# A change to a kernel

A Trainium2 kernel in Tile for eight cores. Each change is traced through the code before it is run; then its result is given, and at the end why.

## The inputs

From the reference program:

~~~python
kernel_name = 'mk_xattn_ffn_d1_seqx_r8_928edb'
~~~

The reference program's inputs, by name, type and shape, before any split over the cores:

~~~text
x: bfloat16 [4, 256, 512]
ctx_4096: bfloat16 [4, 1601, 512]
L0_xattn_Wq: bfloat16 [512, 512]
L0_xattn_Wk: bfloat16 [512, 128]
L0_xattn_Wv: bfloat16 [512, 128]
L0_xattn_Wo: bfloat16 [512, 512]
L0_ffn_gate_w: bfloat16 [16, 512]
L0_ffn_u: bfloat16 [896, 512]
L0_ffn_g: bfloat16 [896, 512]
L0_ffn_d: bfloat16 [512, 896]
~~~

## The kernel

This version passes the check below.

~~~python
import numpy as np
import ml_dtypes
from contextlib import ExitStack
from concourse import mybir
BF = mybir.dt.bfloat16
F32 = mybir.dt.float32
I32 = mybir.dt.int32
ACT = mybir.ActivationFunctionType
ALU = mybir.AluOpType
AX = mybir.AxisListType
NK = 1601
NT = 13
NF = 12
PK, LK = 4, 6
NQ = 64
NCH = 2
def input_shard_spec():
    return {
        "x": (("core_a", "core_b"), "hbm", None),
        "ctx_4096": (("core_a", "core_b"), None, None),
    }
def kernel(tc, ins, outs):
    nc = tc.nc
    x = ins["x"][0]
    ctx = ins["ctx_4096"][0]
    Wq, Wk, Wv, Wo = (ins["L0_xattn_" + n] for n in ("Wq", "Wk", "Wv", "Wo"))
    gw, uw, gg, dw = (ins["L0_ffn_" + n] for n in ("gate_w", "u", "g", "d"))
    out = outs[0]
    ev = np.arange(128)
    mask_np = np.stack([((ev // 16) % n == j) * (1.0 if n == 8 else 0.25) for n in (2, 4, 8) for j in range(n)]
                       + [(ev // 32) % 2 == j for j in range(2)], 1).astype(np.float32)
    sel_np = np.zeros((16, 896), np.float32)
    for e in range(16):
        sel_np[e, e * 56:(e + 1) * 56] = 0.25
    bf = ml_dtypes.bfloat16
    mask_d = nc.inline_tensor(mask_np, name="c_mask")
    ident_d = nc.inline_tensor(np.eye(128, dtype=np.float32).astype(bf), name="c_ident")
    identf_d = nc.inline_tensor(np.concatenate(
        [np.eye(128, dtype=np.float32)], 1), name="c_identf")
    sel_d = nc.inline_tensor(sel_np.astype(bf), name="c_sel")
    PE, ACTE, DVE = mybir.EngineType.PE, mybir.EngineType.Activation, mybir.EngineType.DVE
    with ExitStack() as es:
        cp = es.enter_context(tc.sbuf_pool(name="const", bufs=1))
        wp = es.enter_context(tc.sbuf_pool(name="work", bufs=2))
        ep = es.enter_context(tc.sbuf_pool(name="expp", bufs=4))
        pv = es.enter_context(tc.psum_pool(name="ppv", bufs=1))
        pm = es.enter_context(tc.psum_pool(name="pmi", bufs=2))
        es2 = es.enter_context(ExitStack())
        es3 = es.enter_context(ExitStack())
        ps = es2.enter_context(tc.psum_pool(name="psc", bufs=1))
        x_s = cp.tile([128, 512], BF, name="x_s")
        x_h = cp.tile([128, NCH, 256], BF, name="x_h")
        ctxT = cp.tile([128, 4, 1664], BF, name="ctxT")
        wq_s = cp.tile([128, 4, 512], BF, name="wq_s")
        wqp = cp.tile([128, 4, 4, 8, 16], BF, name="wqp")
        wk_s = cp.tile([128, 4, 128], BF, name="wk_s")
        wv_s = cp.tile([128, 4, 128], BF, name="wv_s")
        wo_s = cp.tile([128, 2, 4, 512], BF, name="wo_s")
        gT = cp.tile([128, 4, 896], BF, name="gT")
        uT = cp.tile([128, 4, 896], BF, name="uT")
        dT = cp.tile([128, 7, 512], BF, name="dT")
        gwT = cp.tile([128, 4, 16], BF, name="gwT")
        mask = cp.tile([128, 16], F32, name="mask")
        kz = cp.tile([128, 128], BF, name="kz")
        c8 = cp.tile([128, 4, 8], BF, name="c8")
        vr = cp.tile([8, 8, 32], BF, name="vr")
        vL = cp.tile([8, 8, 32], BF, name="vL")
        ident = cp.tile([128, 128], BF, name="ident")
        identf = cp.tile([128, 128], F32, name="identf")
        sel = cp.tile([16, 896], BF, name="sel")
        kT = cp.tile([128, NT * 128], BF, name="kT")
        vx = cp.tile([128, NT, 8, 32], BF, name="vx")
        RATE, CAP, FIRST = 1100, 100, 9999
        qz = {(ch, n): cp.tile([128, n, 4, NQ], BF, name=f"qz{ch}{n}") for ch, n in ((0, 2), (0, 4), (1, 2), (1, 4))}
        xn = cp.tile([128, 512], BF, name="xn")
        flags = cp.tile([128, NCH, 16], BF, name="flags")
        flags_all = cp.tile([128, 8, NCH * 16], BF, name="flags_all")
        bad = cp.tile([1, 1], I32, name="bad")
        ones = cp.tile([128, 128], BF, name="ones")
        res_s = [[cp.tile([128, 256], BF, name=f"res{c}{h}") for h in range(2)] for c in range(NCH)]
        every_s = [[cp.tile([64, 8, 256], BF, name=f"every{c}{h}") for h in range(2)] for c in range(NCH)]
        every_all = [e[:] for pair in every_s for e in pair]
        xnT = cp.tile([128, 4, 128], BF, name="xnT")
        es.enter_context(tc.manual_schedule(engines={PE, ACTE, DVE, mybir.EngineType.Pool, mybir.EngineType.SP}))
        CUT = ((0, 256), (256, 640), (640, 1152), (1152, 1600))
        nc.sync.dma_start(out=x_s[:], in_=x)
        nc.scalar.dma_start(out=wq_s[:], in_=Wq.rearrange("(c p) n -> p c n", p=128))
        nc.sync.dma_start_transpose(out=ctxT[:, :, 0:256], in_=ctx[0:256, :])
        nc.scalar.dma_start(out=wk_s[:], in_=Wk.rearrange("(c p) n -> p c n", p=128))
        nc.scalar.preload_act_table(ACT.Sqrt)
        nc.sync.dma_start(out=wv_s[:], in_=Wv.rearrange("(c p) n -> p c n", p=128))
        nc.gpsimd.dma_start(out=ident[:], in_=ident_d[:, :])
        nc.gpsimd.dma_start(out=mask[:], in_=mask_d[:, :])
        for a, b in CUT[1:]:
            nc.sync.dma_start_transpose(out=ctxT[:, :, a:b], in_=ctx[a:b, :])
        at_s = [cp.tile([128, 16, 32], BF, name=f"at{c}") for c in range(NCH)]
        warm = cp.tile([128, 512], BF, name="warm")
        nc.vector.memset(warm[:], 0.0)
        eps = cp.tile([128, 1], F32, name="eps")
        nc.vector.memset(eps[:], 1e-5)
        nc.gpsimd.memset(ones[:], 1.0)
        nc.gpsimd.memset(vx[:, :, :, 16:32], 1.0)
        nc.gpsimd.memset(kT[:, NK:], 0.0)
        nc.gpsimd.memset(kz[:], 0.0)
        nc.gpsimd.memset(vr[:, :, 16:32], 1.0)
        nc.sync.dma_start_transpose(out=gwT[:], in_=gw[:, :])
        nc.sync.dma_start_transpose(out=gT[:], in_=gg[:, :])
        nc.sync.dma_start_transpose(out=uT[:], in_=uw[:, :])
        nc.sync.dma_start_transpose(out=dT[:], in_=dw[:, :])
        cols = [0]
        pe = {"t": 0.0, "mode": None}
        act_t = [0.0]
        def cost(lhsT, out, conc):
            n, m = 1, 1
            for d in out.shape[1:]:
                n *= d
            for d in lhsT.shape[1:]:
                m *= d
            up = lambda v: 32 if v <= 32 else 64 if v <= 64 else 128
            mode = (up(lhsT.shape[0]), up(m))
            cols[0] += n * mode[0] * mode[1] // 16384
            pe["t"] += (0.109 if mode != pe["mode"] else 0.0) + max(n / 1950, 0.033) / conc
            pe["mode"] = mode
        def mm(out, lhsT, rhs, conc=1, **kw):
            cost(lhsT, out, conc)
            nc.tensor.matmul(out, lhsT, rhs, **kw)
        def tr(out, in_, idt):
            cost(in_, out, 0.5 if out.dtype == F32 else 1)
            nc.tensor.transpose(out, in_, idt)
        def clock():
            return pe["t"]
        def rsqrt(y, nv):
            a = wp.tile([128, 1], F32, name="ln_a")
            nc.vector.tensor_scalar(out=y.bitcast(I32), in0=nv.bitcast(I32), scalar1=-0.5,
                                    scalar2=float(0x5F3759DF - (1 << 22) - (1 << 30)), op0=ALU.mult, op1=ALU.add)
            for _ in range(2):
                nc.vector.scalar_tensor_tensor(out=a[:], in0=y, scalar=nv, in1=y, op0=ALU.mult, op1=ALU.mult)
                nc.vector.scalar_tensor_tensor(out=y, in0=a[:], scalar=1.5, in1=y, op0=ALU.add, op1=ALU.mult)
        def qproj(ch):
            qp = pm.tile([128, 512], F32, name="misc")
            for r in range(4):
                for c in range(4):
                    mm(qp[:, r * NQ:(r + 1) * NQ], wqp[:, c, r].rearrange("p g d -> p (g d)"),
                                     xnT[:, c, ch * NQ:(ch + 1) * NQ],
                                     start=(r == 0 and c == 0), stop=(c == 3), skip_group_check=True)
            for n in (2, 4)[:ch + 1]:
                nc.vector.tensor_tensor(
                    out=qz[ch, n][:].rearrange("p j r q -> p j (r q)"),
                    in0=qp[:, 0:256].rearrange("p (o f) -> p o f", o=1).to_broadcast([128, n, 256]),
                    in1=mask[:, n - 2:2 * n - 2].rearrange("p (j o) -> p j o", o=1).to_broadcast([128, n, 256]),
                    op=ALU.mult)
        def kproj(pool, name, a, b, eng):
            kp = pool.tile([128, 512], F32, name=name)
            for c in range(4):
                mm(kp[:, 0:b - a], wk_s[:, c, :], ctxT[:, c, a:b], start=(c == 0), stop=(c == 3))
            eng(kT[:, a:b], kp[:, 0:b - a])
        def vproj(pool, name, t0, t1):
            vp = pool.tile([128, 512], F32, name=name)
            n = min(128, NK - t0 * 128)
            for t in range(t0, t1):
                o = (t - t0) * 128
                for c in range(4):
                    mm(vp[0:n, o:o + 128], ctxT[:, c, t * 128:t * 128 + n], wv_s[:, c, :],
                                     start=(t == t0 and c == 0), stop=(c == 3), skip_group_check=True)
            nc.vector.tensor_copy(vx[0:n, t0:t1, :, 0:16],
                                  vp[0:n, 0:(t1 - t0) * 128].rearrange("p (t g d) -> p t g d", t=t1 - t0, g=8))
        wt_ = ps.tile([128, 1024], F32, name="sc2")
        for _ in range(8):
            mm(wt_[:, 0:512], warm[:, 0:128], warm[:], start=True, stop=True)
        st = wp.tile([128, 6], F32, name="ln_st")
        mv = wp.tile([128, 2], F32, name="ln_mv")
        hv = wp.tile([128, 1], F32, name="ln_v")
        y = wp.tile([128, 1], F32, name="ln_y")
        nc.vector.bn_stats(out=st[:], in_=x_s[:])
        nc.vector.bn_aggr(out=mv[:], in_=st[:])
        nc.scalar.activation(y[:], mv[:, 1:2], ACT.Sqrt, bias=eps[:])
        nc.scalar.preload_act_table(ACT.Exp)
        nc.vector.reciprocal(y[:], y[:])
        nc.vector.tensor_scalar(out=xn[:], in0=x_s[:], scalar1=mv[:, 0:1], scalar2=y[:], op0=ALU.subtract,
                                op1=ALU.mult)
        for c in range(4):
            src = wq_s[:, c, :].rearrange("p (g r d) -> p r g d", g=8, r=4)
            (nc.gpsimd if c == 3 else nc.vector).tensor_copy(wqp[:, c], src)
        with nc.allow_non_contiguous_dma(reason="one key"):
            nc.gpsimd.dma_start(out=ctxT[:, :, 1600:1601], in_=ctx[1600:1601, :].rearrange("o (c p) -> p c o", p=128))
        for h in range(2):
            nc.gpsimd.dma_start(out=x_h[h * 64:(h + 1) * 64],
                                in_=x[:, h * 256:(h + 1) * 256].rearrange("(c q) n -> q c n", q=NQ))
        nc.gpsimd.dma_start(out=identf[:], in_=identf_d[:, :])
        nc.gpsimd.dma_start(out=sel[:], in_=sel_d[:, :])
        nc.gpsimd.memset(wo_s[:], 0.0)
        for a_ in at_s:
            nc.gpsimd.memset(a_[:], 0.0)
        for b in range(2):
            for g in range(4):
                nc.gpsimd.dma_start(
                    out=wo_s[g * 32:g * 32 + 16, b],
                    in_=Wo[(b * 4 + g) * 64:(b * 4 + g + 1) * 64, :].rearrange("(r d) n -> d r n", d=16),
                )
        tp = ps.tile([128, 1536], F32, name="sc3")
        tpb = tp[:, 0:256].bitcast(BF)
        for c in range(4):
            tr(tpb[:, c * 128:(c + 1) * 128], xn[:, c * 128:(c + 1) * 128], ident[:])
        nc.vector.tensor_copy(xnT[:].rearrange("p c q -> p (c q)"), tpb)
        qproj(0)
        kproj(pv, "acc", 0, 256, nc.scalar.copy)
        def vlast():
            a = NF * 128
            for j in range(2):
                nc.gpsimd.tensor_scalar(out=qz[0, 4][:, 2 * j:2 * j + 2].rearrange("p j r q -> p (j r q)"),
                                        in0=qz[0, 2][:].rearrange("p j r q -> p (j r q)"),
                                        scalar1=mask[:, 14 + j:15 + j], scalar2=None, op0=ALU.mult)
            nc.vector.tensor_copy(c8[:], ctxT[:, :, NK - 1:NK].to_broadcast([128, 4, 8]))
            nc.vector.tensor_tensor(out=kz[:, 0:8], in0=mask[:, 6:14], in1=kT[:, NK - 1:NK].to_broadcast([128, 8]),
                                    op=ALU.mult)
            vp = pm.tile([128, 512], F32, name="misc")
            for c in range(4):
                for j in range(2):
                    mm(vp[j * 64:j * 64 + 64, 0:128], ctxT[:, c, a:a + 64], wv_s[:, c, :], conc=2,
                       start=(c == 0), stop=(c == 3), skip_group_check=True)
            for c in range(4):
                mm(vp[0:8, 128:256], c8[:, c, :], wv_s[:, c, :], start=False, stop=(c == 3), skip_group_check=True)
            nc.vector.tensor_copy(vx[:, NF, :, 0:16], vp[:, 0:128].rearrange("p (g d) -> p g d", g=8))
            nc.vector.tensor_copy(vr[:, :, 0:16], vp[0:8, 128:256].rearrange("p (g d) -> p g d", g=8))
            nc.vector.tensor_tensor(out=vL[:], in0=vr[:], op=ALU.mult,
                                    in1=ident[0:8, 0:8].rearrange("p (g o) -> p g o", o=1).to_broadcast([8, 8, 32]))
        def bg0():
            kproj(pm, "misc", 256, 640, nc.vector.tensor_copy)
            yield
            vproj(pm, "misc", 0, 2)
            yield
            for k, v in ((None, 2), (None, 3), (None, 4), ((0, 0), None), (None, None), ((640, 896), None), (None, 5),
                         ((896, 1152), None), (None, 6), (None, 7), ((1152, 1408), None), (None, 8), ((1408, NK), None),
                         (None, 9), (None, 12), (None, 10), (None, 11)):
                if k == (0, 0):
                    qproj(1)
                elif k:
                    kproj(pm, "misc", k[0], k[1], nc.vector.tensor_copy)
                elif v:
                    vproj(pm, "misc", v, v + 1) if v < NF else vlast()
                yield
        es_cc = ExitStack()
        def count_flags(fp):
            mm(fp[0:1, 256:512], ones[:, 0:1], flags_all[:].rearrange("p r k -> p (r k)"), start=True, stop=True,
               skip_group_check=True)
            tot = wp.tile([1, 1], F32, name="tot")
            nc.vector.tensor_reduce(out=tot[:], in_=fp[0:1, 256:512], axis=AX.X, op=ALU.add)
            nc.vector.tensor_scalar(out=bad[:], in0=tot[:], scalar1=float(128 * 8 * NCH * 16), scalar2=None,
                                    op0=ALU.not_equal)
        def send_flags(cc, sem):
            inc = cc.remote_dma_broadcast_einops(flags_all[:], flags[:].rearrange("p c k -> p (c k)"), remote_sem=sem,
                                                 repeat="R p f -> S p R f")
            cc.wait_inc(sem, inc, acquire=[flags_all[:]])
        def send(cc, sems, ch):
            for h in range(2):
                inc = cc.remote_dma_broadcast_einops(every_s[ch][h][:], res_s[ch][h][h * 64:h * 64 + 64, :],
                                                     remote_sem=sems[h], repeat="R p f -> S p R f")
                cc.wait_inc(sems[h], inc, acquire=[every_s[ch][h][:]])
        def store(ch, eng):
            ov = out.rearrange("b (h c q) n -> c q (b h) n", h=2, c=NCH)[ch]
            nc.sync.dma_start(out=ov[:, :, 0:256], in_=every_s[ch][0][:])
            eng.dma_start(out=ov[:, :, 256:512], in_=every_s[ch][1][:])
        late_phase = []
        def tail(ch, acc, final, check=True, other=()):
            def run(mark):
                for v in other:
                    if v == mark:
                        break
            nbank = []
            def heat(b, n):
                for _ in range(n):
                    mm(b[:, 0:512], warm[:, 0:128], warm[:], start=True, stop=True)
            def bank(keep=True):
                if not final or not keep:
                    return pm.tile([128, 512], F32, name="misc")
                if not nbank:
                    es2.close()
                    nbank.append(es3.enter_context(tc.psum_pool(name="pfin", bufs=1)))
                nbank.append(nbank[0].tile([128, 512], F32, name=f"fin{len(nbank)}"))
                return nbank[-1]
            copy2 = nc.scalar.copy if final else nc.vector.tensor_copy
            a1 = wp.tile([128, 16, 32], F32, name="a1")
            rd = wp.tile([128, 16, 1], F32, name="rd")
            aT = wp.tile([128, 16, 32], BF, name="aT")
            at = at_s[ch]
            HB = [slice(0, 8), slice(8, 16)]
            flat = lambda v: v.rearrange("p k d -> p (k d)")
            for b, k in enumerate(HB):
                nc.vector.transpose(flat(a1[:, k]), acc[:, b * 256:(b + 1) * 256])
            for k in HB:
                nc.vector.reciprocal(rd[:, k], a1[:, k, 16:17])
            xp = None
            fl = wp.tile([128, 16, 1], F32, name="fl")
            def check_sums():
                if check:
                    den = a1[:, :, 16:17]
                    nc.vector.tensor_scalar(out=fl[:], in0=den, scalar1=1e-20, scalar2=None, op0=ALU.is_ge)
                    nc.vector.scalar_tensor_tensor(out=flags[:, ch].rearrange("p (k o) -> p k o", o=1), in0=den,
                                                   scalar=1e30, in1=fl[:], op0=ALU.is_le, op1=ALU.mult)
            if final:
                xq, xp = bank(), bank()
                mm(xp[:, 0:256], ident[:], x_h[:, ch, :], start=True, stop=False, skip_group_check=True)
            for k in HB:
                nc.vector.tensor_tensor(out=at[:, k, 0:16], in0=a1[:, k, 0:16], in1=rd[:, k].to_broadcast([128, 8, 16]),
                                        op=ALU.mult)
            for k in HB:
                nc.vector.transpose(flat(aT[:, k]), flat(at[:, k]))
            check_sums()
            yield 2.2
            if final:
                late_phase.append(1)
                nc.scalar.preload_act_table(ACT.Silu)
                run("down")
                nc.scalar.preload_act_table(ACT.Sqrt)
                heat(xq, 3)
                cc = es_cc.enter_context(tc.collective(replica_groups=[list(range(8))], sems=5,
                                                    shared_outs=[flags_all[:]] + every_all))
                send_flags(cc, cc.sems[0])
            if not final:
                xp = bank()
                mm(xp[:, 0:256], ident[:], x_h[:, ch, :], start=True, stop=False, skip_group_check=True)
            for b in range(2):
                for r in range(4):
                    k = b * 8 + r * 2
                    for h in range(2):
                        mm(xp[h * 64:h * 64 + 64, 0:256], aT[:, k:k + 2].rearrange("p k d -> p (k d)"),
                           wo_s[:, b, r, h * 256:(h + 1) * 256], start=False, stop=(b == 1 and r == 3),
                           conc=2, skip_group_check=True)
                    yield 0
            x1 = xp[:, 0:256]
            st = wp.tile([128, 6], F32, name="ln_st")
            mv = wp.tile([128, 2], F32, name="ln_mv")
            hv = wp.tile([128, 1], F32, name="ln_v")
            y = wp.tile([128, 1], F32, name="ln_y")
            nc.vector.bn_stats(out=st[:], in_=x1)
            nc.vector.bn_aggr(out=mv[:], in_=st[:])
            nc.vector.scalar_tensor_tensor(out=mv[:, 1:2], in0=mv[:, 0:1], scalar=mv[:, 0:1], in1=mv[:, 1:2],
                                           op0=ALU.mult, op1=ALU.add)
            ms = wp.tile([128, 2], F32, name="ms")
            m2 = wp.tile([128, 2], F32, name="m2")
            for h in range(2):
                o_, i_ = slice(h * 64, h * 64 + 64), slice(64 - h * 64, 128 - h * 64)
                nc.vector.tensor_scalar(out=ms[o_, 0:1], in0=mv[i_, 0:1], scalar1=0.5, scalar2=None, op0=ALU.mult)
                nc.vector.tensor_scalar(out=ms[o_, 1:2], in0=mv[i_, 1:2], scalar1=0.5, scalar2=1e-5, op0=ALU.mult,
                                        op1=ALU.add)
            nc.vector.scalar_tensor_tensor(out=m2[:], in0=mv[:], scalar=0.5, in1=ms[:], op0=ALU.mult, op1=ALU.add)
            nc.vector.scalar_tensor_tensor(out=hv[:], in0=m2[:, 0:1], scalar=m2[:, 0:1], in1=m2[:, 1:2],
                                           op0=ALU.mult, op1=ALU.subtract)
            if final:
                nc.scalar.activation(y[:], hv[:], ACT.Sqrt, scale=-2.0)
                nc.scalar.preload_act_table(ACT.Silu)
                nc.vector.reciprocal(y[:], y[:])
            else:
                rsqrt(y[:], hv[:])
            x2f = wp.tile([128, 256], F32, name="x2f")
            for c in range(2):
                cs = slice(c * 128, (c + 1) * 128)
                nc.vector.tensor_scalar(out=x2f[:, cs], in0=x1[:, cs], scalar1=m2[:, 0:1], scalar2=y[:],
                                        op0=ALU.subtract, op1=ALU.mult)
            if final:
                run(None)
                send(cc, cc.sems[3:5], 0)
                store(0, nc.sync)
                heat(xq, 7)
            else:
                x1t = wp.tile([128, 256], F32, name="x1")
                nc.vector.tensor_copy(x1t[:], x1)
                x1 = x1t[:]
            yield 3.4
            x2T = wp.tile([128, 2, 2, 64], BF, name="x2T")
            x2lT = wp.tile([128, 2, 2, 64], BF, name="x2lT")
            tp = xq if final else bank()
            for c in range(2):
                tr(tp[:, c * 128:(c + 1) * 128], x2f[:, c * 128:(c + 1) * 128], identf[:, 0:128])
            v2, v2l = (w[:].rearrange("p c h q -> p (c h q)") for w in (x2T, x2lT))
            R2 = 2.0 ** 0.5
            if final:
                nc.scalar.mul(v2, tp[:, 0:256], R2)
            else:
                nc.vector.tensor_scalar(out=v2, in0=tp[:, 0:256], scalar1=R2, scalar2=None, op0=ALU.mult)
            nc.vector.scalar_tensor_tensor(out=v2l, in0=tp[:, 0:256], scalar=R2, in1=v2, op0=ALU.mult,
                                           op1=ALU.subtract)
            CH = [(0, 0), (0, 1), (1, 0), (1, 1)]
            yield 0.6
            def gu1(b, o, wt, m, fst):
                for k, (c, h) in enumerate(CH):
                    mm(b[:, o:o + 64], wt[:, h * 2 + c, m * 128:(m + 1) * 128], x2T[:, c, h, :],
                       start=fst and k == 0, stop=(k == 3), skip_group_check=True)
            def gu(b, o, wt, m0, m1, fst):
                for m in range(m0, m1):
                    gu1(b, o + (m - m0) * 64, wt, m, fst and m == m0)
            parts = ((0, 2), (2, 4), (4, 7))
            done = []
            def ffn(m0, m1):
                n = (m1 - m0) * 64
                b = bank()
                done.append((m0, m1, b[:, 0:n], b[:, n:2 * n]))
                for k, wt in enumerate((gT, uT)):
                    for m in range(m0, m1):
                        gu1(b, k * n + (m - m0) * 64, wt, m, k == 0 and m == m0)
                        yield 0
            lp = bank()
            if not final:
                first = ffn(*parts[0])
                next(first)
                yield 0
                next(first)
                yield 0
            if final:
                b1, b2 = bank(), bank()
            for j, w in enumerate((x2T, x2lT)):
                for k, (c, h) in enumerate(CH):
                    mm(lp[0:64, 0:16], w[:, c, h, :], gwT[:, h * 2 + c, :], start=(j == 0 and k == 0),
                       stop=(j == 1 and k == 3), skip_group_check=True)
                if final:
                    gu(b1, j * 192, gT, j * 3, 3 + j, j == 0)
            lg = wp.tile([64, 16], F32, name="lg")[:]
            m8 = wp.tile([64, 8], F32, name="m8")
            nm = wp.tile([64, 1], F32, name="nm")
            tt = wp.tile([64, 16], F32, name="tt")
            mk = wp.tile([64, 16], F32, name="mk")
            wb = wp.tile([64, 16], BF, name="wb")
            if final:
                lg = lp[0:64, 0:16]
            else:
                nc.vector.tensor_copy(lg, lp[0:64, 0:16])
            nc.vector.max(out=m8[:], in_=lg)
            nc.vector.tensor_scalar(out=nm[:], in0=m8[:, 0:1], scalar1=m8[:, 1:2], scalar2=-0.5, op0=ALU.add,
                                    op1=ALU.mult)
            nc.vector.tensor_scalar(out=mk[:], in0=lg, scalar1=m8[:, 1:2], scalar2=None, op0=ALU.is_ge)
            def gatew(wtp):
                wtb = wtp[0:16, 64:96].bitcast(BF)
                tr(wtb, wb[:], ident[0:64, 0:64])
                wT = wp.tile([16, 64], BF, name="wT")
                if final:
                    nc.scalar.mul(wT[:], wtb, 2.0)
                else:
                    copy2(wT[:], wtb)
                return wT
            wB = wp.tile([128, 448], BF, name="wB")
            def gateb(wT):
                wbp = bank(False)
                for m in range(7):
                    mm(wbp[:, m * 64:(m + 1) * 64], sel[:, m * 128:(m + 1) * 128], wT[:],
                                     start=(m == 0), stop=True, skip_group_check=True)
                if final:
                    return wbp
                nc.vector.tensor_copy(wB[:, 0:128], wbp[:, 0:128])
                nc.vector.tensor_copy(wB[:, 128:448], wbp[:, 128:448])
                return wB
            def gate():
                nc.scalar.activation(tt[:], lg, ACT.Tanh, bias=nm[:])
                act_t[0] += 0.2
                nc.vector.scalar_tensor_tensor(out=wb[:], in0=tt[:], scalar=1.0, in1=mk[:], op0=ALU.add, op1=ALU.mult)
            hT = wp.tile([128, 7, 64], BF, name="hT")
            halves = ((0, 4), (4, 7))
            if final:
                gate()
                gu(b2, 256, gT, 4, 7, True)
                gu(b2, 0, uT, 0, 4, False)
                gu(b1, 256, uT, 4, 7, False)
                wT = gatew(lp)
                wB = gateb(wT)
                heat(xq, 2)
                gub = [(b1[:, 0:256], b2[:, 0:256]), (b2[:, 256:448], b1[:, 256:448])]
            th_ = {}
            def act_late(m0, m1, g_, u_):
                n = (m1 - m0) * 64
                sg = wp.tile([128, 256], F32, name="sg")
                us = wp.tile([128, 256], F32, name="us")
                nc.scalar.activation(sg[:, 0:n], g_, ACT.Silu)
                nc.scalar.mul(us[:, 0:n], u_, 2.0)
                nc.gpsimd.tensor_tensor(out=us[:, 0:n], in0=us[:, 0:n], in1=wB[:, m0 * 64:m1 * 64], op=ALU.mult)
                nc.gpsimd.tensor_tensor(out=hT[:, m0:m1].rearrange("p m q -> p (m q)"), in0=sg[:, 0:n],
                                        in1=us[:, 0:n], op=ALU.mult)
            def act1(m0, m1, g_, u_):
                n = (m1 - m0) * 64
                th = th_[m0] = wp.tile([128, 256], F32, name="th")
                if final:
                    nc.scalar.activation(th[:, 0:n], g_, ACT.Silu)
                else:
                    nc.scalar.activation(th[:, 0:n], g_, ACT.Tanh, scale=0.5)
                    act_t[0] += 0.047 + n / 1200
                    nc.vector.scalar_tensor_tensor(out=th[:, 0:n], in0=th[:, 0:n], scalar=1.0, in1=g_,
                                                   op0=ALU.add, op1=ALU.mult)
            def act2(m0, m1, g_, u_):
                n = (m1 - m0) * 64
                th = th_[m0]
                uw_ = wp.tile([128, 256], F32, name="uw")
                hm = hT[:, m0:m1].rearrange("p m q -> p (m q)")
                wm = wB[:, m0 * 64:m1 * 64]
                if final:
                    nc.vector.tensor_tensor(out=uw_[:, 0:n], in0=th[:, 0:n], in1=u_, op=ALU.mult)
                    nc.vector.tensor_tensor(out=hm, in0=uw_[:, 0:n], in1=wm, op=ALU.mult)
                else:
                    nc.vector.tensor_tensor(out=uw_[:, 0:n], in0=u_, in1=wm, op=ALU.mult)
                    nc.vector.tensor_tensor(out=hm, in0=th[:, 0:n], in1=uw_[:, 0:n], op=ALU.mult)
            if final:
                for (m0, m1), (g_, u_) in zip(halves, gub):
                    act1(m0, m1, g_, u_)
                    act2(m0, m1, g_, u_)
                dp = xp[:, 0:256]
            else:
                yield 0
                tl = clock()
                for _ in first:
                    yield 0
                yield max(0.75 - (clock() - tl), 0)
                gate()
                yield 0.35
                wT = gatew(lp)
                act1(*done[0])
                yield 0.3
                gateb(wT)
                act2(*done[0])
                yield 0.85
                for p_ in parts[1:]:
                    yield from ffn(*p_)
                    if late_phase:
                        act_late(*done[-1])
                    else:
                        act1(*done[-1])
                        act2(*done[-1])
                    yield 0
                yield 0.9
                yield "down"
                dp = bank()[:, 0:256]
            for m in range(7):
                if not final and m:
                    yield 0
                for h in range(2):
                    mm(dp[h * 64:h * 64 + 64, :], hT[:, m, :], dT[:, m, h * 256:(h + 1) * 256],
                                     start=(m == 0 and not final), stop=(m == 6), conc=2, skip_group_check=True)
            if final:
                nc.scalar.copy(res_s[ch][0][0:64, :], dp[0:64, :])
                nc.vector.tensor_copy(res_s[ch][1][64:128, :], dp[64:128, :])
                send(cc, cc.sems[1:3], ch)
                es_cc.close()
                count_flags(lp)
                store(ch, nc.scalar)
            else:
                for h in range(2):
                    p = slice(h * 64, h * 64 + 64)
                    nc.vector.tensor_tensor(out=res_s[ch][h][p, :], in0=dp[p, :], in1=x1[p, :], op=ALU.add)
            yield 0
        banks = []
        for ch in range(NCH):
            for t in range(NF):
                banks += [(ch, t, s) for s in range(4)]
                if t == (9, 5)[ch]:
                    banks += [(ch, NF, s) for s in (PK, PK + 1, LK)]
        groups = []
        while banks:
            n = 2 if len(groups) % 2 else 3
            groups.append(sorted(banks[:n], key=lambda v: v[2] == LK))
            banks = banks[n:]
        def width(grp):
            return len(grp) * 512 - (256 if grp[-1][2] == LK else 0)
        def mixed(grp):
            return grp[0][0] != grp[-1][0]
        def scores(i, fill=0):
            grp = groups[i]
            n = 2 if i % 2 else 3
            sc = ps.tile([128, n * 512], F32, name=f"sc{n}")
            if fill > 0:
                mm(sc[:, 0:fill], warm[:, 0:128], warm[:, 0:fill], start=True, stop=True)
            for k, (ch, t, s) in enumerate(grp):
                o = k * 512
                q2, q4 = (qz[ch, m][:].rearrange("p j r q -> p j (r q)") for m in (2, 4))
                if s == LK:
                    for j in range(2):
                        mm(sc[:, o:o + 256], kz[:], q2[:, j], start=(j == 0), stop=(j == 1), skip_group_check=True)
                    continue
                if s >= PK:
                    for u in range(2):
                        p = slice((s - PK) * 64, (s - PK) * 64 + 64)
                        for j in range(2):
                            mm(sc[j * 64:j * 64 + 64, o + u * 256:o + u * 256 + 256], kT[p, t * 128:t * 128 + 64],
                               q4[p, 2 * u + j], conc=2, start=(u == 0), stop=True, skip_group_check=True)
                    continue
                n = 4 if ch == 1 and i % 2 and grp[0][2] % 2 else 2
                j = 2 * s % n
                p = slice((2 * s - j) * 16, (2 * s - j + n) * 16)
                mm(sc[:, o:o + 512], kT[p, t * 128:(t + 1) * 128],
                   qz[ch, n][p, j:j + 2].rearrange("p j r q -> p (j r q)"), start=True, stop=True, conc=len(grp))
            return sc
        accs = [None, None]
        def pvmm(ch, g, v, ex, start=False):
            p = (g % 4) * 32
            mm(accs[ch][p:p + 32, (g // 4) * 256:(g // 4 + 1) * 256], v, ex, start=start, stop=False, conc=3,
               skip_group_check=True)
        def values(ch, t, s, ex, n=128):
            if accs[ch] is None:
                accs[ch] = pv.tile([128, 512], F32, name="acc")
            if s == LK:
                for b in range(2):
                    mm(accs[ch][:, b * 256:b * 256 + 256], vL[:, b * 4:b * 4 + 4, :].rearrange("p g d -> p (g d)"),
                       ex[0:8, 0:256], start=False, stop=True, skip_group_check=True)
                return
            for u in range(2 if s >= PK else 1):
                for j in range(2):
                    if s >= PK:
                        p = slice(j * 64, j * 64 + 64)
                        g = 2 * (2 * (s - PK) + u) + j
                        pvmm(ch, g, vx[p, t, g, :], ex[p, u * 256:u * 256 + 256])
                    else:
                        g = 2 * s + j
                        pvmm(ch, g, vx[:, t, g, :], ex[:, j * 256:j * 256 + 256], t == 0 and g < 4)
        bg = bg0()
        pend = [scores(0), scores(1)]
        next(bg)
        late = []
        swapped = hold = False
        ready = 0.0
        debt, t0 = [-CAP], [clock()]
        span = lambda j: 0.047 + width(groups[j]) / 1200 if j < len(groups) else 0.0
        landed = [clock()] * 2
        act_t[0] = clock()
        for i, grp in enumerate(groups):
            sc = pend.pop(0)
            w = width(grp)
            ex = ep.tile([128, 1536], BF, name="ex")
            nc.scalar.activation(ex[:, 0:w], sc[:, 0:w], ACT.Exp)
            act_t[0] = max(act_t[0], landed[i]) + span(i)
            pe["t"] = max(pe["t"], act_t[0] + 0.065)
            if i + 2 < len(groups):
                pend.append(scores(i + 2, 512 if hold and i > 2 else 256 if i + 3 < len(groups) and mixed(groups[i + 2]) else 0))
                landed.append(pe["t"] + 0.19)
            if i == 0:
                next(bg)
            for v in late:
                values(*v)
            hold = bool(late)
            late = []
            swap = False
            for k, (ch, t, s) in enumerate(grp):
                v = (ch, t, s, ex[:, k * 512:(k + 1) * 512])
                if i == 0 or ch == 1 and mixed(grp):
                    late.append(v)
                else:
                    values(*v)
                swap = swap or (ch == 0 and t == NF - 1 and s == 3)
            if swap:
                for _ in bg:
                    pass
                bg = tail(0, accs[0], False)
                swapped = True
            due = act_t[0] + span(i + 1) + span(i + 2) - 0.19 - (0.263 + 0.109) - 0.1
            if i >= len(groups) - 3:
                due = act_t[0] + span(i + 1) + span(i + 2) - 0.3 * (len(groups) - 1 - i)
            debt[0] = max(debt[0] + RATE * (clock() - t0[0]) - cols[0], -CAP)
            cols[0], t0[0] = 0, clock()
            hold = hold or late or swap
            def top_up():
                fill = int(min(debt[0], 1024, (due - clock() - 0.109) * 1950)) // 32 * 32
                if fill >= 64 and i + 2 < len(groups):
                    dst = pm.tile([128, 512], F32, name="misc") if hold else accs[-1 if accs[1] else 0]
                    for n in (min(fill, 512), fill - 512):
                        if n > 0:
                            mm(dst[:, 0:n], warm[:, 0:128], warm[:, 0:n], start=bool(hold), stop=bool(hold),
                               skip_group_check=True)
                debt[0] = max(debt[0] + RATE * (clock() - t0[0]) - cols[0], -CAP)
                cols[0], t0[0] = 0, clock()
            if debt[0] > FIRST:
                top_up()
            if swapped:
                while clock() >= ready and clock() + 0.15 <= due:
                    lat = next(bg, None)
                    if lat is None:
                        break
                    if lat == "down":
                        break
                    ready = clock() + lat if lat else ready
            elif i % 2:
                next(bg, None)
                next(bg, None)
            elif i == 0:
                next(bg)
            debt[0] = max(debt[0] + RATE * (clock() - t0[0]) - cols[0], -CAP)
            cols[0], t0[0] = 0, clock()
            top_up()
        for _ in tail(1, accs[1], True, other=bg):
            pass
        def slow(big):
            late_phase.clear()
            mx = wp.tile([128, 32], F32, name="mx")
            nmx = wp.tile([128, 2, 32], BF, name="nmx")
            mT = wp.tile([64, 128], BF, name="mT")
            dl = wp.tile([64, 32], BF, name="dl")
            md = cp.tile([64, 32, 64], BF, name="md")
            for h in range(32):
                g, r = divmod(h, 4)
                p = slice(g // 2 * 32, g // 2 * 32 + 32)
                row = big.tile([128, 2048], F32, name="row")
                for ch in range(NCH):
                    for o in range(0, NK, 512):
                        n = min(512, NK - o)
                        nc.tensor.matmul(row[ch * 64:ch * 64 + 64, o:o + n], qz[ch, 2][p, g % 2, r, :], kT[p, o:o + n],
                                         start=True, stop=True, skip_group_check=True)
                nc.vector.tensor_reduce(out=mx[:, h:h + 1], in_=row[:, 0:NK], axis=AX.X, op=ALU.max)
            nc.vector.tensor_scalar(out=nmx[:, 0], in0=mx[:], scalar1=-1.0, scalar2=None, op0=ALU.mult)
            nc.vector.scalar_tensor_tensor(out=nmx[:, 1], in0=mx[:], scalar=-1.0, in1=nmx[:, 0], op0=ALU.mult,
                                           op1=ALU.subtract)
            mp = pm.tile([128, 512], F32, name="misc")[0:64, 0:64].bitcast(BF)
            nc.tensor.transpose(mp, nmx[:].rearrange("p a h -> p (a h)"), ident[:])
            nc.vector.tensor_copy(mT[:], mp)
            nc.vector.tensor_tensor(out=dl[:], in0=ident[0:64, 0:32], in1=ident[0:64, 32:64], op=ALU.add)
            for ch in range(NCH):
                nc.vector.tensor_tensor(
                    out=md[:],
                    in0=mT[:, ch * 64:ch * 64 + 64].rearrange("p (o q) -> p o q", o=1).to_broadcast([64, 32, 64]),
                    in1=dl[:].rearrange("p (h o) -> p h o", o=1).to_broadcast([64, 32, 64]), op=ALU.mult)
                mdf = md[:].rearrange("p h q -> p (h q)")
                accs[ch] = pv.tile([128, 512], F32, name="acc")
                for t in range(NT + 1):
                    n = 128 if t < NF else 64 if t == NF else 1
                    ko = t * 128 if t <= NF else NK - 1
                    sc = big.tile([128, 2048], F32, name="row")
                    for s in range(4):
                        p = slice(s * 32, s * 32 + 32)
                        so = sc[0:n, s * 512:(s + 1) * 512]
                        nc.tensor.matmul(so, ones[0:64, 0:n], mdf[:, s * 512:(s + 1) * 512], start=True, stop=False,
                                         skip_group_check=True)
                        nc.tensor.matmul(so, kT[p, ko:ko + n],
                                         qz[ch, 2][p, 0:2].rearrange("p j r q -> p (j r q)"), start=False, stop=True,
                                         skip_group_check=True)
                    ex = cp.tile([128, 2048], BF, name="ex_s")
                    nc.scalar.activation(ex[0:n, :], sc[0:n, :], ACT.Exp)
                    for g in range(8):
                        pvmm(ch, g, vx[0:n, t, g, :] if t <= NF else vr[0:1, g, :], ex[0:n, g * 256:(g + 1) * 256],
                             t == 0 and g < 4)
                for _ in tail(ch, accs[ch], False, False):
                    pass
                with tc.collective(replica_groups=[list(range(8))], shared_outs=[e[:] for e in every_s[ch]],
                                   sems=2) as cc:
                    send(cc, cc.sems, ch)
                store(ch, nc.sync)
        es3.close()
        flag = nc.values_load(bad[0:1, 0:1], min_val=0, max_val=1)
        with tc.If(flag != 0):
            with tc.psum_pool(name="pslow", bufs=1) as big:
                slow(big)
~~~

## The check

Each version is built for the chip and then run in the instruction-level simulator with its race detector on. The run must end, and the outputs must be finite and agree with the reference within bounds. A version can fail by a data race, a semaphore race, a deadlock, NaN or inf, wrong values, a read of memory that it has not written, or a refusal by the build. The simulator fills memory that was never written with NaN and refuses most reads of bytes that still belong to an earlier tile. Tile gives a tile its slot at its first write; tiles of one tag take their slots in the order in which the code first writes them, while other ready work may be reordered; a deadlock over slots is found when the kernel is built.

## Change 1, to the kernel above

~~~diff
--- before.py
+++ after.py
@@ -229,16 +229,15 @@
             yield
             vproj(pm, "misc", 0, 2)
             yield
-            for k, v in ((None, 2), (None, 3), (None, 4), ((0, 0), None), (None, None), ((640, 896), None), (None, 5),
-                         ((896, 1152), None), (None, 6), (None, 7), ((1152, 1408), None), (None, 8), ((1408, NK), None),
-                         (None, 9), (None, 12), (None, 10), (None, 11)):
-                if k == (0, 0):
-                    qproj(1)
-                elif k:
-                    kproj(pm, "misc", k[0], k[1], nc.vector.tensor_copy)
-                elif v:
-                    vproj(pm, "misc", v, v + 1) if v < NF else vlast()
-                yield
+        def kstep(a, b):
+            return lambda: kproj(pm, "misc", a, b, nc.vector.tensor_copy)
+        def vstep(v):
+            return lambda: vproj(pm, "misc", v, v + 1)
+        todo = [(2, 0, 0.4, vstep(2)), (3, 0, 0.4, vstep(3)), (5, 2, 0.65, kstep(640, 896)), (5, 0, 0.4, vstep(4)),
+                (7, 2, 0.4, vstep(5)), (8, 4, 0.65, kstep(896, 1152)), (8, 2, 0.4, vstep(6)), (10, 4, 0.4, vstep(7)),
+                (11, 7, 0.65, kstep(1152, 1408)), (11, 4, 0.4, vstep(8)), (13, 7, 0.4, vstep(9)),
+                (13, 8, 0.65, kstep(1408, NK)), (14, 8, 0.9, vlast), (15, 0, 0.65, lambda: qproj(1)),
+                (16, 8, 0.4, vstep(10)), (17, 8, 0.4, vstep(11))]
         es_cc = ExitStack()
         def count_flags(fp):
             mm(fp[0:1, 256:512], ones[:, 0:1], flags_all[:].rearrange("p r k -> p (r k)"), start=True, stop=True,
@@ -547,7 +546,7 @@
         for ch in range(NCH):
             for t in range(NF):
                 banks += [(ch, t, s) for s in range(4)]
-                if t == (9, 5)[ch]:
+                if t == (10, 5)[ch]:
                     banks += [(ch, NF, s) for s in (PK, PK + 1, LK)]
         groups = []
         while banks:
@@ -661,6 +660,7 @@
                                skip_group_check=True)
                 debt[0] = max(debt[0] + RATE * (clock() - t0[0]) - cols[0], -CAP)
                 cols[0], t0[0] = 0, clock()
+            print("DBG", i, round(act_t[0]-span(i),2), round(clock(),2), round(due,2), int(debt[0]), bool(hold))
             if debt[0] > FIRST:
                 top_up()
             if swapped:
@@ -671,11 +671,9 @@
                     if lat == "down":
                         break
                     ready = clock() + lat if lat else ready
-            elif i % 2:
-                next(bg, None)
-                next(bg, None)
-            elif i == 0:
-                next(bg)
+            else:
+                while todo and (todo[0][0] <= i or todo[0][1] <= i and clock() + todo[0][2] <= due):
+                    todo.pop(0)[3]()
             debt[0] = max(debt[0] + RATE * (clock() - t0[0]) - cols[0], -CAP)
             cols[0], t0[0] = 0, clock()
             top_up()
~~~

### Trace

**Step 1. Hunks in order.**
- Hunk 1: `bg0` stops after `kproj(256,640)` and `vproj(0,2)`. The other projections become `todo` entries `(deadline, earliest, slack, fn)`. They write `kT`, `vx`, `qz[1,*]`, `qz[0,4]`, `kz`, `vr` and `vL` through tag `misc`.
- Hunk 2: the extra banks `(ch, NF, PK/PK+1/LK)` of chunk 0 go after t=10 instead of t=9.
- Hunk 3: a host-side `print`.
- Hunk 4: the loop pops `todo` at the end of iteration i when `todo[0][0] <= i`, or when `todo[0][1] <= i and clock() + todo[0][2] <= due`.

**Step 2. Group map.** Even i holds three banks from 5i/2, and odd i holds two. For t<=10 in chunk 0 the bank index is 4t+s. The extras are 44, 45, 46, and t=11 is 47..50. The first groups by tile are t2→3, t3→4, t4→6, t5→8, t6→9, t7→11, t8→12, t9→14, t10→16 (banks 40,41,42), PK→17, LK→18, t11→18. Bank 51, the first of chunk 1, is in group 20.

**Step 3. Order inside an iteration.** `pend.append(scores(i + 2, ...))` comes first, then `values(*v)` for group i, then `todo`. A `kT` slice for group j must therefore be popped by iteration j-3, and a `vx` tile for group i by iteration i-1.

**Step 4. Are the K deadlines early enough?** Columns 640:896 (t5,6) feed scores(8) at i=6, deadline 5. Columns 896:1152 feed scores(11) at i=9, deadline 8. Columns 1152:1408 feed scores(14) at i=12, deadline 11. Columns 1408:1601 feed scores(17) at i=15, deadline 13. `vlast` fills `qz[0,4]` for i=15 and `kz` for scores(18) at i=16, deadline 14. `qproj(1)` serves scores(20) at i=18, deadline 15. All hold, and `vlast` follows `kstep(1408, NK)`, whose last key it reads.

**Step 5. Are the V deadlines early enough?** The last permitted iterations are v2:2, v3:3, v4:5, v5:7, v6:8, v7:10, v8:11, v9:13, v12:16, v11:17. All match. For v10, group 16 allows iteration 15 at the latest, but the entry is `(16, 8, 0.4, vstep(10))`. With the extras after t=9, t=10 would start at bank 43, in group 17, where 16 would be right. Hunk 2 pulled t=10 forward. Can slack pop it by i=15 anyway?

**Step 6. Cost model.** Exp spans are 1.327 and 0.900, so `due` = act_t + 1.565. Scores cost 0.372. Values cost 0.372 for three banks and 0.284 for two. V costs 0.372 (0.263 with no mode change), and a 256-wide K costs 0.634. Time 0 is loop entry.
- i=0: act 1.327, PE 1.392; scores and `vproj(0,2)` give 2.398; due 2.892; v2 pops, 2.660.
- i=1: 3.579 after both value groups, due 3.792; none.
- i=2: 4.363, due 5.119; v3, 4.735.
- i=3: 5.391, due 6.019; K needs 6.041, none; a fill of 192 columns gives 5.599.
- i=4: act 5.781, 6.589, due 7.346; K640, 7.223.
- i=5: 7.879; v4 forced, 8.250.
- i=6: 8.994, due 9.573; v5 and a fill, 9.464.
- i=7: 10.120, due 10.473; fill, 10.442.

**Step 7. Middle and later trips.**
- i=8: 11.185, due 11.800; K896 and v6 forced, 12.082.
- i=9: 12.738, due 12.700; none.
- i=10: 13.481; v7, 13.853.
- i=11: landed[11] 12.644 moves act to 13.544; 14.509, due 15.109; K1152 and v8 forced, 15.406.
- i=12: 16.149, due 16.436; v9 needs 16.549, none.
- i=13: 16.805; v9 and K1408 forced, 17.573.
- i=14: act 17.295; 18.317, due 18.860; `vlast` (0.743) forced, 19.060.
- i=15: act 18.195, due 19.760; scores(17), with its PK bank, and the values give 19.956, already past due. `qproj(1)` is forced, 20.593. v10 needs 20.993 <= 19.760, which is false.

The miss is about 1.2 µs. The list is strictly in order, so v10 could not have gone before `qproj(1)`. Even a changed near-threshold decision (0.022 at i=3) would move only early work; it leaves the tail packed against the deadlines at 13, 14 and 15.

**Step 8. What iteration 16 reads.** Group 16 is not mixed and i is not 0, so nothing is late. `values(0, 10, s, ex)` issues `pvmm(ch, g, vx[:, t, g, :], ...)` for t=10, g=0..5. The writers of `vx` are `nc.gpsimd.memset(vx[:, :, :, 16:32], 1.0)`, `vproj`, and `vlast` for t=12. Columns 0:16 of tile 10 have no writer yet, because `vstep(10)` is popped only after these matmuls. Tile derives dependencies from program order, so the later write waits for the read and cannot precede it. The bytes are unwritten SBUF, filled with NaN.

**Step 9. Would the fallback hide it?** The flags look at `a1[:, :, 16:17]`, the sum from the ones columns, which stays finite. `bad` need not be set, and the bad numerators reach the output. The read has happened in any case.

**Step 10. Other places.** `todo` ends at i=17, before the swap at i=20, so `for _ in bg: pass` drains only the finished `bg0`. Bank order does not affect `start`, since `t == 0 and g < 4` remains first. The moved steps write `misc` and evacuate it at once, so slots turn over. The `print` creates no instruction.

**Step 11. Weighing.** One fault is found, fixed by program order and independent of the schedule: six stationary operands at i=16 read `vx` tile 10 before `vproj` writes it. The forecast is a failure by a read of never-written memory.

Verdict before the run: it reads memory that it has not written, or goes out of bounds (chance of passing: 4 in 100).

### Result

The version read memory that it had not written, or went out of bounds.

~~~text
concourse.bass_interp.WorkerFailure: Worker process crashed during simulation: 1 (exit code 1), 2 (exit code 1), 3 (exit code 1), 4 (exit code 1), 5 (exit code 1), 6 (exit code 1), 7 (exit code 1), 8 (exit code 1)
Worker 1 raised RuntimeError: Attempt to read data for sbuf tensor vx_133 (id: 27) accessed memory that's partially uninitialized
(The other workers' errors are in this exception's `raised`, and on stderr.)
~~~

## Trying a fix

Steps 5, 7 and 8 found this fault: worker 1's `vx_133` is the partially uninitialized `vx`, whose tile 10 `values` reads at i=16 before `vstep(10)` is popped. The repair must force that entry by i=15, in keeping with the bank move to `t == (10, 5)[ch]`.

~~~diff
--- before.py
+++ after.py
@@ -238,5 +238,5 @@
                 (11, 7, 0.65, kstep(1152, 1408)), (11, 4, 0.4, vstep(8)), (13, 7, 0.4, vstep(9)),
                 (13, 8, 0.65, kstep(1408, NK)), (14, 8, 0.9, vlast), (15, 0, 0.65, lambda: qproj(1)),
-                (16, 8, 0.4, vstep(10)), (17, 8, 0.4, vstep(11))]
+                (15, 8, 0.4, vstep(10)), (17, 8, 0.4, vstep(11))]
         es_cc = ExitStack()
         def count_flags(fp):
~~~

After `qproj(1)` leaves the list at i=15, deadline 15 forces `vstep(10)` in the same trip, whatever the modelled clock says. All other K and V deadlines match their first readers. The new load crowds i=15, but the later trips have no projection after i=17, so the modelled clock should still be before `due` at i=20, where `tail(0)` can first read the accumulator. A hidden second fault is the remaining risk, and it looks small. Chance of passing: 88 in 100.

The patched version passed the check.

The run confirms that forcing `vstep(10)` at i=15 cures the read; the patched version was not run on a chip. It gives up only the leave to hold that step until i=16. The try's "All other K and V deadlines match their first readers" is too strong: `kstep(1408, NK)` carries 13 against a latest 14, and `vlast` 14 against 16 for `vx` tile 12. Both are early and safe.

## Why change 1 failed

The rule comes from the loop: its V reads precede the pops, so a V tile first read in group i must be popped by i-1. Before the change, `bg0` advanced twice on odd trips and issued tile 10 at i=15, while its first read came in group 17. A chip would be harmed (not run): the matmuls would multiply whatever SBUF held. The ones columns keep the sums finite, so `check_sums` need not trigger the fallback.

The trace in hindsight. The forecast was right, by the real cause. Step 5 decided it, setting the latest iteration 15 against the printed deadline 16; step 7 closed the only escape, since `qproj(1)` stands ahead of v10 in the list and the slack test fails after it. The group map and g=0..5 hold, and the other K and V deadlines are early enough.

Step 10 is false on one small point: "drains only the finished `bg0`". `bg0` is suspended at its last `yield` until the swap at i=20, then ends without issuing anything, so the conclusion stands. Two smaller slips change nothing. Step 1 has `qz[0,4]` and `kz` written through tag `misc`, but `vlast` makes them from `qz[0,2]` and from `mask` and `kT`, with no PSUM tile. Step 5 says "All match", but `vlast` carries 14 against a latest 16 for tile 12. That earlier value is needed for `qz[0,4]`, which scores(17) reads at i=15.

The failing run and the pass of the patched version settle that v10 was written too late; they do not test step 9's claim about the fallback.

To carry over. When background work gets deadlines and the consumption order shifts in the same change, recompute the iteration that issues each consumer's first read and require the deadline to fall before that iteration, counting that the pop comes after its reads. Here `values` of group i goes out in iteration i, but for the late banks (those of group 0 and chunk 1's in a mixed group), which go out in iteration i+1, and from group 2 on `scores` of group j already goes out in iteration j-2. Splitting or delaying a step requires the same check for every buffer it writes.
